# A change to a kernel

A Trainium2 kernel in raw Bass. Each change is traced through the code before it is run; then its result is given, and at the end why.

## The inputs

From the reference program:

~~~python
kernel_name = 'mk_perceiver_d2_seqx_r8_82b5a5'
~~~

The reference program's inputs, by name, type and shape:

~~~text
x: float32 [2, 128, 128]
ctx_1024: float32 [2, 2048, 128]
fside_BxSxS2_0: float32 [2, 128, 2048]
mask_1xSxS2_if1: int32 [1, 128, 2048]
mask_BxSxS2_ik1: int32 [2, 128, 2048]
L0_xattn_Wq: float32 [128, 128]
L0_xattn_bq: float32 [128]
L0_xattn_Wk: float32 [128, 128]
L0_xattn_bk: float32 [128]
L0_xattn_Wv: float32 [128, 128]
L0_xattn_bv: float32 [128]
L0_xattn_Wo: float32 [128, 128]
L0_xattn_bo: float32 [128]
L0_attn_W_write: float32 [128, 128]
L0_attn_W_read: float32 [128, 128]
L0_attn_decay: float32 []
L0_attn_log_alpha: float32 []
L0_ffn_w_gate: float32 [8, 128]
L0_ffn_w_fc: float32 [8, 64, 128]
L0_ffn_w_proj: float32 [8, 128, 64]
L1_xattn_wq_k: float32 [128, 128]
L1_xattn_wq_b: float32 [128]
L1_xattn_wk_k: float32 [128, 128]
L1_xattn_wk_b: float32 [128]
L1_xattn_wv_k: float32 [128, 128]
L1_xattn_wv_b: float32 [128]
L1_xattn_wo_k: float32 [128, 128]
L1_xattn_wo_b: float32 [128]
L1_attn_W_qkv: float32 [384, 128]
L1_attn_b_qkv: float32 [384]
L1_ffn_norm_g: float32 [128]
L1_ffn_norm_b: float32 [128]
L1_ffn_slot_g: float32 [128]
L1_ffn_slot_b: float32 [128]
L1_ffn_scale: float32 [1]
L1_ffn_slot_embeds: float32 [16, 64, 128]
L1_ffn_Wg: float32 [16, 128, 256]
L1_ffn_bg: float32 [16, 256]
L1_ffn_Wu: float32 [16, 128, 256]
L1_ffn_bu: float32 [16, 256]
L1_ffn_Wd: float32 [16, 256, 128]
L1_ffn_bd: float32 [16, 128]
~~~

## The kernel

This version passes the check below. Parts that the changes do not touch are left out, as marked.

~~~python
from contextlib import ExitStack
import concourse.bass as bass
from concourse import mybir
ALU = mybir.AluOpType
ACT = mybir.ActivationFunctionType
AX_X = mybir.AxisListType.X
F32 = mybir.dt.float32
BF16 = mybir.dt.bfloat16
I32 = mybir.dt.int32
B, N, D, T = 2, 128, 128, 2048
C = T // 128
HALF = T // 2
HEADS, DH = 16, 8
PARTS = 3
ROWS = PARTS * PARTS * DH
E0, I0 = 8, 64
E1, SLOTS, F1 = 16, 64, 256
NS = E1 * SLOTS
PAIRS = E1 // 2
EPS = 1e-5
MASKED = 1e9
CAUSAL = 1e30
FAR = 3e38
# ... lines 24 to 29 stand in the diff
S1_SCALE = float(DH) ** -0.5
# ... lines 31 to 37 stand in the diff
         ("wq1_b", 1), ("bq_self", 1), ("bk_self", 1), ("norm_g", 1), ("norm_b", 1), ("slot_g", 1), ("slot_b", 1), ("scale", 1))
SIGNALS = """
start_in first_in second_in third_in ctxt_in0 ctxt_in1 ctxr_in mask0_in mask1_in0 mask1_in1 g_in0 g_in1 slots_in wg_in wu_in wd_in bd_in
ones_set dve_chain pool_chain mask0_ready spread_ready
var_ready rstd_ready xn_ready xnt_psum xnt_ready
# ... lines 43 to 52 stand in the diff
ln_psum ln_max combine_exp ls_psum ls_max dispatch_exp dispatch_ready dt_psum dt_dve dt_act ct_psum ct_dve ct_act
sl_psum slots_ready g_psum u_psum gate_ready hmid_ready eo_psum eo_ready y_psum out_ready out_saved
""".split()
def columns(packed, names):
    views, at = {}, 0
# ... lines 58 to 61 left out
def build(nc, a, out, k_dram, q_dram):
    with ExitStack() as ctx:
        def sb(name, shape, dt=F32):
            return ctx.enter_context(nc.sbuf_tensor(name, shape, dt))
        s = {name: ctx.enter_context(nc.semaphore(name)) for name in SIGNALS}
        keys_in = [s[f"keys_in{i}"] for i in range(RING)]
        start = sb("start", [128, sum(n for _, n in START)])
        first = sb("first", [128, sum(n for _, n in FIRST)])
# ... lines 70 to 72 left out
        ident = w["ident"]
# ... lines 74 to 77 left out
        g_t = sb("g_t", [128, B, C, N])
# ... lines 79 to 83 left out
        lg = sb("lg", [128, 2, T])
        pg = sb("pg", [128, 2, T])
        pc = sb("pc", [128, 2, 512])
# ... lines 87 to 89 left out
        k_full = [pc[:, :, :].rearrange("p a n -> p (a n)"), se_t[:, :]]
        se = se_t[:, :].rearrange("p (k d) -> p k d", d=D)
        spread = sb("spread", [128, 4, 5 * PARTS * DH], BF16)
# ... lines 93 to 95 left out
        wd = g_t[:, :, :, :].rearrange("p b c n -> p (b c n)").rearrange("p (e k o) -> p e k o", e=E1, k=2)
        bd = kw[:, 2 * T:2 * T + PAIRS * D].rearrange("p (k o) -> p k o", k=PAIRS)
        weights = [t.rearrange("p (c h n) -> p c h n", c=C, h=2)
                   for t in (pg[:, :, :].rearrange("p a t -> p (a t)"), kw[:, 0:2 * T])]
        x = [w["x"].rearrange("p (b d) -> p b d", b=B)] + [sb(f"x{i}", [128, B, D])[:, :, :] for i in range(1, 6)]
        xb = sb("xb", [128, B, D])
        xn = sb("xn", [128, B, D])
        xnt = sb("xnt", [128, B, N + 2])
        stats = sb("stats", [128, 8, 6])
        mv = sb("mv", [128, 8, 2])
        ve = sb("ve", [128, 8])
# ... lines 107 to 112 stand in the diff
        q_split = sb("q_split", [128, PARTS, B * N], BF16)
        heads_sb = sb("heads_sb", [128, 256])
        cols = sb("cols", [128, 96])
        m0 = cols[:, 0:4]
        flag, nflag, bias0, m0c, den0, rinv0 = (cols[:, 4 + 2 * i:6 + 2 * i] for i in range(6))
# ... lines 118 to 126 left out
        den1 = sb("den1", [128, ITEMS])
        rinv1 = sb("rinv1", [128, ITEMS])
        router = sb("router", [128, 8, B * E0])
        versus = sb("versus", [128, 3, B * E0 * E0])
        ps = ctx.enter_context(nc.psum_tensor("ps", [128, 8, 512], F32))
        def wide(slot):
            return ps[:, 2 * slot:2 * slot + 2, :].rearrange("p a n -> p (a n)")
        combine = lg[:, 0, :].rearrange("p (b k n) -> p b k n", b=B, k=PAIRS)
        combine_t = lg[:, 1, :].rearrange("p (b k n) -> p b k n", b=B, k=PAIRS)
# ... lines 136 to 141 left out
        hid = lg[:, 0, 0:1024]
        hid_t = lg[:, 1, 0:1024].rearrange("p (b k n) -> p b k n", b=B, k=4)
# ... lines 144 to 147 left out
        def xt(b):
            return xnt[:, b, 1:N + 1]
# ... lines 150 to 152 left out
        def _(sp):
            sp.dma_start(start[:, :], a["start"]).then_inc(s["start_in"], 16)
            sp.dma_start(first[:, :], a["first"]).then_inc(s["first_in"], 16)
            sp.dma_start(ctx_t[:, 0, :], a["ctx_t"][:, 0, :]).then_inc(s["ctxt_in0"], 16)
            sp.dma_start(mask0.bitcast(I32), a["mask0"]).then_inc(s["mask0_in"], 16)
            sp.dma_start(ctx_t[:, 1, :], a["ctx_t"][:, 1, :]).then_inc(s["ctxt_in1"], 16)
            sp.dma_start(second[:, 0:sum(n for _, n in SECOND)], a["second"]).then_inc(s["second_in"], 16)
            sp.dma_start(ctx_r[:, :, :, :], a["ctx_r"]).then_inc(s["ctxr_in"], 16)
            sp.dma_start(third[:, :], a["third"]).then_inc(s["third_in"], 16)
            def load_mask(b):
                sp.dma_start(mask1[:, b, :].bitcast(I32), a["mask1"][:, b, :]).then_inc(s[f"mask1_in{b}"], 16)
            def load_group(b):
                sp.dma_start(g_t[:, b], a["g_t"][:, b]).then_inc(s[f"g_in{b}"], 16)
            def save_keys(b):
                sp.wait_ge(s["k_parts"], 2 * b + 2)
                for p in range(PARTS):
                    sp.dma_start(k_dram[b, :, p], k_parts[:, p, b, :]).then_inc(s[f"k_saved{b}"], 16)
            def load_keys(i):
                b, h = i // HEADS, i % HEADS
                if i >= RING:
                    sp.wait_ge(s["scores_psum"], 2 * (i - RING) + 2)
                sp.dma_start(keys[:, i % RING, :], k_dram[b, h].rearrange("p d t -> (p d) t").unsqueeze(0)
                             .to_broadcast([PARTS, PARTS * DH, T])).then_inc(keys_in[i % RING], 16)
# ... lines 176 to 178 left out
            sp.wait_ge(s["s0_masked"], 4)
            load_group(1)
            save_keys(0)
            sp.wait_ge(s["k_saved0"], 16 * PARTS)
# ... lines 183 to 185 left out
            def save_queries(b):
                for r in range(PARTS):
                    sp.dma_start(q_dram[r, b].rearrange("d h n -> h d n"), q_split[:, r, b * N:(b + 1) * N])                      .then_inc(s[f"q_saved{b}"], 16)
            def load_queries(b, heads, signal):
                sp.wait_ge(s[f"q_saved{b}"], 16 * PARTS)
                for r in range(PARTS):
                    sp.dma_start(queries[PARTS * DH * r:PARTS * DH * (r + 1), b, heads, :].rearrange("r h n -> r (h n)"),
                                 q_dram[r, b][:, heads].rearrange("d h n -> d (h n)").unsqueeze(0)
                                 .to_broadcast([PARTS, DH, (heads.stop - heads.start) * N])).then_inc(signal, 16)
            sp.wait_ge(s["q_parts"], PARTS)
# ... lines 196 to 198 left out
            sp.wait_ge(s["k_saved1"], 16 * PARTS)
            sp.wait_ge(s["vp_psum"], 4)
            sp.wait_ge(s["o0_psum"], 2)
# ... lines 202 to 206 left out
            for i in range(RING, ITEMS):
                load_keys(i)
                if i == RING:
                    load_queries(1, slice(0, HEADS), s["queries_in1"])
                if i % 3 == 0 and i // 3 - 2 < len(extra):
                    to, frm, signal = extra[i // 3 - 2]
                    if signal == "wd_in":
                        sp.wait_ge(s["pg_dve"], 2 * HEADS)
# ... lines 215 to 221 stand in the diff
            sp.wait_ge(s["out_saved"], 16)
        @block.gpsimd
        def _(pool):
            chain = [0]
            def link(ins):
                chain[0] += 1
                ins.then_inc(s["pool_chain"], 1)
                pool.wait_ge(s["pool_chain"], chain[0])
# ... lines 230 to 232 left out
            link(pool.memset(minus_half[:, :], -0.5))
            pool.memset(ones[:, :], 1.0).then_inc(s["ones_set"], 1)
            pool.memset(xnt[:, :, 0:1], 0.0).then_inc(s["ones_set"], 1)
            link(pool.memset(spread[:, :, :], 0.0))
            inverse_root(0)
            pool.wait_ge(s["mask0_in"], 16)
            pool.tensor_scalar(mask0, mask0.bitcast(I32), -MASKED, MASKED, ALU.mult, ALU.add).then_inc(s["mask0_ready"], 1)
            def split(kb):
# ... lines 241 to 243 left out
                pool.wait_ge(s["kp_copied"], kb + 1)
# ... lines 245 to 251 left out
            def bias_values(vb):
                b, half = vb // 2, vb % 2
                pool.wait_ge(s["v_copied"], vb + 1)
                rows = v[:, b, half * 8:half * 8 + 8, :]
                pool.tensor_tensor(rows, rows, w["wv1_b_rows"].unsqueeze(1).to_broadcast([128, 8, D]), ALU.add)\
                    .then_inc(s["v_ready"], 1)
            pool.wait_ge(s["third_in"], 16)
            pool.tensor_scalar(spread[:, :, 2 * PARTS * DH:3 * PARTS * DH].rearrange("q n (p d) -> q n p d", p=PARTS),
                               w["select"].rearrange("q (n d) -> q n d", n=4).unsqueeze(2)
                               .to_broadcast([128, 4, PARTS, DH]), 1.0, 0.0, ALU.mult, ALU.add).then_inc(s["spread_ready"], 1)
# ... lines 262 to 267 left out
            widen_mask(0)
            inverse_root(3)
            bias_values(0)
            bias_values(1)
# ... lines 272 to 278 stand in the diff
                for n, q in enumerate((1, 3)):
                    pool.wait_ge(s["pt_copied"], 2 * i + n + 1)
                    if n == 0 and i == 2:
                        pool.wait_ge(s["k_saved1"], 16 * PARTS)
                    if n == 0 and i % 2 == 0 and i >= 4:
                        pool.wait_ge(s["pv_psum"], i // 2 - 1)
                    pool.tensor_tensor(weights[i // 2 % 2][:, 4 * q:4 * q + 4, i % 2, :],
                                       pc[:, n, :].rearrange("p (c n) -> p c n", c=4), g_t[:, b, 4 * q:4 * q + 4, :], ALU.mult)\
                        .then_inc(s["pg_pool"], 1)
# ... lines 288 to 292 left out
        def _(act):
            act.wait_ge(s["first_in"], 16)
            act.activation(e1col, w["decay"], ACT.Exp, scale=-1.0).then_inc(s["decay_exp"], 1)
            act.wait_ge(s["decay_one"], 1)
            act.activation(lgam, e1col, ACT.Ln).then_inc(s["decay_log"], 1)
            act.activation(alpha, w["log_alpha"], ACT.Exp).then_inc(s["decay_exp"], 1)
            for b in range(B):
                act.wait_ge(s["s0_args"], b + 1)
                act.activation(lg[:, b, :], lg[:, b, :], ACT.Exp, bias=bias0[:, b:b + 1], scale=nflag[:, b:b + 1],
                               accum_out=den0[:, b:b + 1]).then_inc(s["s0_exp"], 1)
            act.wait_ge(s["second_in"], 16)
            act.wait_ge(s["decay_one"], 2)
            act.activation(w["steps"], w["steps"], ACT.Exp, scale=lgam).then_inc(s["decay_log"], 1)
            def copy_keys(kb):
                b, half = kb // 2, kb % 2
                act.wait_ge(s["kp_psum"], kb + 1)
                if kb >= 2:
                    act.wait_ge(s["k_parts"], kb - 1)
                act.activation(k_full[kb % 2], wide(kb % 2), ACT.Identity, bias=w["wk1_b"])
                act.activation(k_parts[:, 0, b, half * HALF:(half + 1) * HALF], wide(kb % 2), ACT.Identity,
                               bias=w["wk1_b"]).then_inc(s["kp_copied"], 1)
            def copy_values(vb):
                b, half = vb // 2, vb % 2
# ... lines 316 to 329 stand in the diff
                act.wait_ge(s["qr_psum"], g + 1)
                act.activation(queries[:, 0, 4 * g:4 * g + 4, :].rearrange("r h n -> r (h n)"), ps[0:ROWS, 4 + g, :],
                               ACT.Copy).then_inc(s["queries_ready"], 1)
            copy_queries(0)
            copy_queries(1)
            def exponentials(i):
                act.wait_ge(s["scores_masked"], 2 * i + 2)
                act.activation(ring[i % 3], ring[i % 3], ACT.Exp, bias=mn[:, 2 * (i % 3) + 1:2 * (i % 3) + 2],
                               scale=-1.0, accum_out=den1[:, i:i + 1]).then_inc(s["exp_ready"], 1)
            def copy_quarter(i, n):
# ... lines 340 to 346 stand in the diff
                    act.wait_ge(s["heads_psum"], g)
                act.activation(heads_sb[:, :], ps[:, 6, 0:256], ACT.Copy).then_inc(s["heads_copied"], 1)
            exponentials(0)
            for i in range(ITEMS):
                if i % 2 == 0 and i >= 4:
# ... lines 352 to 359 stand in the diff
            act.wait_ge(s["gain_ready"], 2)
            act.activation(se_t[:, :], wide(0), ACT.Identity, scale=sg, bias=sbias).then_inc(s["set_ready"], 1)
            act.wait_ge(s["k2_psum"], 1)
            act.activation(t1[:, :], ps[:, 5, 0:256], ACT.Identity, bias=w["bk_self"]).then_inc(s["k2_ready"], 1)
            for b in range(B):
                act.wait_ge(s["cs_masked"], b + 1)
                act.activation(lg[:, 0, b * N:(b + 1) * N], lg[:, 0, b * N:(b + 1) * N], ACT.Exp, bias=m2[:, b:b + 1],
# ... lines 367 to 373 left out
            for g in (2, 3):
                act.wait_ge(s["dt_psum"], g + 1)
                act.activation(dispatch_group(g), bank_group(g), ACT.Copy).then_inc(s["dt_act"], 1)
            for b in range(B):
                act.wait_ge(s["ln_max"], b + 1)
                act.activation(combine[:, b, :, :], wide(b).rearrange("p (k n) -> p k n", k=PAIRS), ACT.Exp,
                               bias=m_c[:, b:b + 1], accum_out=den_c[:, b:b + 1]).then_inc(s["combine_exp"], 1)
# ... lines 381 to 390 left out
            act.wait_ge(s["ct_psum"], 2)
            act.activation(combine_t[:, 1], wide(1).rearrange("p (k n) -> p k n", k=PAIRS), ACT.Copy).then_inc(s["ct_act"], 1)
# ... lines 393 to 395 left out
        def _(dve):
            chain = [0]
            def link(ins):
                chain[0] += 1
                ins.then_inc(s["dve_chain"], 1)
                dve.wait_ge(s["dve_chain"], chain[0])
            def step(ins):
                chain[0] += 1
                ins.then_inc(s["dve_chain"], 1)
            def normalise(xin, xout, k, between=None):
                for b in range(B):
                    step(dve.bn_stats(stats[:, b, :], xin[:, b, :]))
                dve.wait_ge(s["dve_chain"], chain[0])
                for b in range(B):
                    step(dve.bn_aggr(mv[:, b, :], stats[:, b, :]))
                dve.wait_ge(s["dve_chain"], chain[0])
# ... lines 412 to 416 left out
                for b in range(B):
                    dve.tensor_scalar(xout[:, b, :], xin[:, b, :], mv[:, b, 0:1], rstd[:, b:b + 1],
                                      ALU.subtract, ALU.mult).then_inc(s["xn_ready"], 1)
# ... lines 420 to 423 left out
            def fold_sources():
                dve.wait_ge(s["first_in"], 16)
                dve.tensor_tensor(t2[:, 0:1], w["bq"], w["bk"], ALU.mult).then_inc(s["fold_src"], 1)
                dve.tensor_scalar(wob[:, :], w["wo"], w["bv"], None, ALU.mult).then_inc(s["fold_src"], 1)
# ... lines 428 to 432 left out
            dve.wait_ge(s["decay_exp"], 1)
            dve.tensor_scalar(e1col, e1col, 1.0, None, ALU.add).then_inc(s["decay_one"], 1)
# ... lines 435 to 441 left out
            for b in range(B):
# ... lines 443 to 454 left out
                dve.scalar_tensor_tensor(out=bias0[:, o], in0=m0c[:, o], scalar=rowc[:, o], in1=f,
                                         op0=ALU.subtract, op1=ALU.mult).then_inc(s["s0_args"], 1)
            dve.wait_ge(s["decay_log"], 1)
            dve.tensor_scalar(lgam, lgam, -1.0, None, ALU.mult).then_inc(s["decay_one"], 1)
            link(dve.tensor_tensor(xb[:, :, :], x[0], w["bo_rows"].unsqueeze(1).to_broadcast([128, B, D]), ALU.add))
            link(dve.tensor_tensor(xb[:, :, :], xb[:, :, :],
                                   folds[:, 256:384].unsqueeze(1).to_broadcast([128, B, D]), ALU.add))
            for b in range(B):
# ... lines 463 to 466 left out
                link(dve.reciprocal(rinv0[:, b:b + 1], den0[:, b:b + 1]))
            def end_cross_attention(b):
                dve.wait_ge(s["y0_psum"], b + 1)
                link(dve.scalar_tensor_tensor(out=x[1][:, b, :], in0=ps[:, 7, b * N:(b + 1) * N],
                                              scalar=rinv0[:, b:b + 1], in1=xb[:, b, :], op0=ALU.mult, op1=ALU.add))
            for b in range(B):
                dve.wait_ge(s["o0_psum"], b + 1)
                dve.tensor_copy(t1[:, b * N:(b + 1) * N], ps[:, 6, b * N:(b + 1) * N]).then_inc(s["o0_ready"], 1)
                end_cross_attention(b)
            def zero_future():
                dve.wait_ge(s["decay_log"], 2)
# ... lines 478 to 490 stand in the diff
            link(dve.tensor_tensor(x[2][:, :, :], x[1][:, :, :], xb[:, :, :], ALU.add))
            normalise(x[2], xn, 2)
            keep_transpose(2)
            l, shifted, ex, rank, wts, gates = (router[:, i, :] for i in (0, 1, 2, 3, 4, 5))
# ... lines 495 to 497 left out
            def over_rest(t):
                return t.unsqueeze(2).to_broadcast([128, B, E0])
            dve.wait_ge(s["rl_psum"], 1)
            link(dve.tensor_copy(l, ps[:, 7, 0:16]))
            link(dve.tensor_reduce(top, by_batch(l), AX_X, ALU.max))
            dve.tensor_tensor(by_batch(shifted), by_batch(l), over_rest(top), ALU.subtract).then_inc(s["logits_max"], 1)
            me = by_batch(l).unsqueeze(3).to_broadcast([128, B, E0, E0])
            cube = [versus[:, i, :].rearrange("p (b e j) -> p b e j", b=B, e=E0) for i in range(3)]
            for b in range(B):
                other = by_batch(l)[:, b, :].unsqueeze(1).to_broadcast([128, E0, E0])
                link(dve.tensor_tensor(cube[0][:, b], other, me[:, b], ALU.is_gt))
                link(dve.tensor_tensor(cube[1][:, b], other, me[:, b], ALU.is_equal))
                link(dve.tensor_tensor(cube[1][:, b], cube[1][:, b], w["lower"].rearrange("p (e j) -> p e j", e=E0), ALU.mult))
            link(dve.tensor_tensor(versus[:, 2, :], versus[:, 0, :], versus[:, 1, :], ALU.add))
            link(dve.tensor_reduce(rank, versus[:, 2, :].rearrange("p (e j) -> p e j", j=E0), AX_X, ALU.add))
            dve.wait_ge(s["router_exp"], 1)
            link(dve.scalar_tensor_tensor(out=wts, in0=rank, scalar=1.5, in1=ex, op0=ALU.is_lt, op1=ALU.mult))
            link(dve.tensor_reduce(pair, by_batch(wts), AX_X, ALU.add))
# ... lines 516 to 529 stand in the diff
                dve.tensor_tensor(sbias, w["slot_b"], w["scale"], ALU.mult).then_inc(s["gain_ready"], 1)
            normalise(x[3], xn, 3, next_bias)
            keep_transpose(3)
            link(dve.tensor_tensor(xb[:, :, :], x[3][:, :, :], w["wo1_b_rows"].unsqueeze(1).to_broadcast([128, B, D]), ALU.add))
            dve.wait_ge(s["q1_psum"], 1)
            link(dve.tensor_scalar(t0[:, :], ps[:, 5, 0:256], w["wq1_b"], -S1_SCALE, ALU.add, ALU.mult))
            for p in range(PARTS - 1):
                dve.tensor_copy(q_split[:, p, :], t0[:, :]).then_inc(s["q_parts"], 1)
                dve.wait_ge(s["q_parts"], p + 1)
                if p == 0:
                    link(dve.tensor_tensor(t0[:, :], t0[:, :], q_split[:, p, :], ALU.subtract))
            dve.tensor_tensor(q_split[:, 2, :], t0[:, :], q_split[:, 1, :], ALU.subtract).then_inc(s["q_parts"], 1)
            def mask_scores(i, half):
                b, slot = i // HEADS, 2 * (i % 3) + half
                if i % HEADS == 0:
                    dve.wait_ge(s["mask1_ready"], b + 1)
                dve.wait_ge(s["scores_psum"], 2 * i + half + 1)
                if half == 0 and i >= 3:
                    dve.wait_ge(s["pt_psum"], 4 * (i - 2))
                if half:
                    dve.wait_ge(s["scores_masked"], 2 * i + 1)
                dve.tensor_tensor_reduce(ring[i % 3][:, half * HALF:(half + 1) * HALF], wide(half),
# ... lines 552 to 569 stand in the diff
                        dve.wait_ge(s["slots_in"], 16)
                    link(dve.bn_stats(stats[:, k, :], se[:, k, :]))
                    link(dve.bn_aggr(mv[:, k, :], stats[:, k, :]))
                    if k == 7:
                        dve.tensor_scalar(ve[:, :], mv[:, :, 1:2].rearrange("p b o -> p (b o)"), EPS, None, ALU.add)\
                           .then_inc(s["var_ready"], 1)
                elif k >= 10:
                    dve.wait_ge(s["rstd_ready"], 5)
                    for t in range(2 * (k - 10), 2 * (k - 10) + 2):
                        dve.tensor_scalar(se[:, t, :], se[:, t, :], mv[:, t, 0:1], rstd[:, t:t + 1],
                                          ALU.subtract, ALU.mult).then_inc(s["se_ready"], 1)
            mask_scores(0, 0)
            mask_scores(0, 1)
# ... lines 583 to 595 stand in the diff
            link(dve.reciprocal(rinv1[:, :], den1[:, :]))
            dve.wait_ge(s["heads_psum"], ITEMS // 2)
            dve.tensor_tensor(t0[:, :].rearrange("p (i d) -> p i d", d=DH), ps[:, 6, 256:512].rearrange("p (i d) -> p i d", d=DH),
                              rinv1[:, :].unsqueeze(2).to_broadcast([128, ITEMS, DH]), ALU.mult).then_inc(s["at_ready"], 1)
            dve.wait_ge(s["att_psum"], 1)
            dve.tensor_copy(t1[:, :], ps[:, 4, 0:256]).then_inc(s["att_ready"], 1)
            dve.wait_ge(s["wo_psum"], 1)
            link(dve.tensor_tensor(x[4][:, :, :].rearrange("p b d -> p (b d)"), ps[:, 5, 0:256],
                                   xb[:, :, :].rearrange("p b d -> p (b d)"), ALU.add))
# ... lines 605 to 607 left out
            dve.tensor_scalar(t0[:, :], ps[:, 7, 0:256], w["bq_self"], -S0_SCALE, ALU.add, ALU.mult).then_inc(s["q2_ready"], 1)
            dve.wait_ge(s["cs_psum"], 1)
            for b in range(B):
                dve.tensor_tensor_reduce(lg[:, 0, b * N:(b + 1) * N], ps[:, 4, b * N:(b + 1) * N], w["future"], 1.0, FAR,
                                         ALU.add, ALU.min, m2[:, b:b + 1]).then_inc(s["cs_masked"], 1)
            dve.wait_ge(s["v2_psum"], 1)
            dve.tensor_tensor(t2[:, :].rearrange("p (b n) -> p b n", b=B), ps[:, 3, 0:256].rearrange("p (b n) -> p b n", b=B),
                              w["bv_rows"].unsqueeze(1).to_broadcast([128, B, D]), ALU.add).then_inc(s["v2_ready"], 1)
            dve.wait_ge(s["pst_psum"], 1)
            dve.tensor_copy(t1[:, :], ps[:, 5, 0:256]).then_inc(s["pst_ready"], 1)
# ... lines 618 to 624 left out
            dve.tensor_scalar(t0[:, :], ps[:, 6, 0:256], w["norm_g"], w["norm_b"], ALU.mult, ALU.add).then_inc(s["xft_ready"], 1)
# ... lines 626 to 642 left out
            def combine_maximum(b):
                dve.wait_ge(s["ln_psum"], b + 1)
                dve.tensor_reduce(m_c[:, b:b + 1], wide(b), AX_X, ALU.max, negate=True).then_inc(s["ln_max"], 1)
# ... lines 646 to 653 left out
            for n in range(2):
                dve.wait_ge(s["sl_psum"], n + 1)
                dve.tensor_copy(slots_t[:, n * PAIRS:(n + 1) * PAIRS, :, :].rearrange("p e b n -> p b e n"),
                                wide(2 + n).rearrange("p (b e n) -> p b e n", b=B, e=PAIRS)).then_inc(s["slots_ready"], 1)
            dve.wait_ge(s["combine_exp"], 2)
            link(dve.reciprocal(rinv_c, den_c))
            dve.wait_ge(s["bd_in"], 16)
            def by_gate(e):
# ... lines 662 to 664 left out
                for k in range(2):
                    dve.wait_ge(s["gate_ready"], 2 * e + k + 1)
                    dve.scalar_tensor_tensor(out=hmid[:, e % 4, k, :], in0=ps[:, 6 + e % 2, k * 128:(k + 1) * 128],
                                             scalar=w["bu"][:, 2 * e + k:2 * e + k + 1], in1=gate_h[:, e % 2, k, :],
                                             op0=ALU.add, op1=ALU.mult).then_inc(s["hmid_ready"], 1)
            def add_down_bias(p):
                dve.wait_ge(s["eo_psum"], p + 1)
                if p >= 2:
# ... lines 673 to 682 stand in the diff
                by_gate(2 * p + 1)
            add_down_bias(PAIRS - 1)
            dve.wait_ge(s["y_psum"], PAIRS)
            for b in range(B):
                dve.scalar_tensor_tensor(out=x[4][:, b, :], in0=ps[:, b, 0:128], scalar=rinv_c[:, b:b + 1],
                                         in1=x[5][:, b, :], op0=ALU.mult, op1=ALU.add).then_inc(s["out_ready"], 1)
        @block.tensor
        def _(pe):
            mm, tp = pe.matmul, pe.transpose
            def transpose_rows(k, ready, src=xn):
                for b in range(B):
                    pe.wait_ge(s["xn_ready"], ready + b + 1)
                    ins = tp(ps[:, 6, b * N:(b + 1) * N], src[:, b, :], ident)
                ins.then_inc(s["xnt_psum"], 1)
            def keep_busy(n, bank):
                for _ in range(n):
                    mm(ps[:, bank, 0:128], ones[:, :], ones[:, :], start=True, stop=True)
# ... lines 700 to 708 left out
            mm(ps[:, 7, 386:387], ones[:, :], t2[:, 0:1], start=True, stop=True).then_inc(s["fold_psum"], 1)
# ... lines 710 to 714 left out
            mm(ps[:, 4, 0:256], folds[:, 0:128], xt2, start=True, stop=True).then_inc(s["qp_psum"], 1)
# ... lines 716 to 729 left out
            def project_keys(kb):
                b, half = kb // 2, kb % 2
                if kb < 2:
                    pe.wait_ge(s["s0_masked"], 3 + kb)
                else:
                    pe.wait_ge(s["kp_copied"], kb - 1)
# ... lines 736 to 739 left out
            def project_values(vb):
                b, half = vb // 2, vb % 2
                if vb < 2:
                    pe.wait_ge(s["kp_copied"], 3 + vb)
                else:
                    pe.wait_ge(s["v_copied"], vb - 1)
# ... lines 746 to 769 left out
            def project_context(b):
                pe.wait_ge(s["o0_ready"], b + 1)
                mm(ps[:, 7, b * N:(b + 1) * N], t1[:, b * N:(b + 1) * N], folds[:, 128:256], start=True, stop=True)\
# ... lines 773 to 779 left out
                weigh_context(0, q)
                transpose_first(1, q)
            project_context(0)
            for q in range(4):
# ... lines 784 to 794 stand in the diff
            ins.then_inc(s["st_psum"], 1)
# ... lines 796 to 806 stand in the diff
            pe.wait_ge(s["xnt_ready"], 3)
            for b in range(B):
                ins = mm(ps[:, 7, b * E0:(b + 1) * E0], xt(b), w["wgate_t"], start=True, stop=True)
            ins.then_inc(s["rl_psum"], 1)
            for b in range(B):
                ins = mm(ps[:, 4 + b, :], xt(b), w["wfc_t"], start=True, stop=True)
# ... lines 813 to 830 stand in the diff
            pe.wait_ge(s["third_in"], 16)
            mm(ps[:, 5, 0:256], w["wq1"], xt2, start=True, stop=True).then_inc(s["q1_psum"], 1)
            project_values(3)
            def spread_queries(g):
                rows = slice(32 * g, 32 * g + 32)
                for j in range(4):
                    for r in range(PARTS):
# ... lines 838 to 840 left out
                        ins = mm(ps[0:ROWS, 4 + g, j * N:(j + 1) * N], spread[rows, j, at:at + ROWS],
                                 q_split[rows, r, 0:N], start=(r == 0), stop=(r == PARTS - 1))
                ins.then_inc(s["qr_psum"], 1)
            def scores(i, half):
                b, h = i // HEADS, i % HEADS
                if half == 0:
# ... lines 847 to 851 left out
                    if i == HEADS // 2:
                        pe.wait_ge(s["queries_in0"], 16 * PARTS)
                    if i == HEADS:
                        pe.wait_ge(s["queries_in1"], 16 * PARTS)
                if i >= 1:
                    pe.wait_ge(s["scores_masked"], 2 * i + half - 1)
                for n in range(2):
                    at = half * HALF + n * 512
                    ins = mm(ps[:, 2 * half + n, :], queries[:, b, h, :], keys[:, i % RING, at:at + 512],
# ... lines 861 to 871 stand in the diff
                    c = 4 * q + n
                    ins = tp(ps[:, bank, n * 128:(n + 1) * 128], ring[i % 3][:, c * 128:(c + 1) * 128], ident)
                ins.then_inc(s["pt_psum"], 1)
            def weigh_values(g, q):
                i = 2 * g
                b, h = i // HEADS, i % HEADS
                if q == 0 and h == 0:
# ... lines 879 to 885 stand in the diff
                             weights[g % 2][:, c, :, :].rearrange("p h n -> p (h n)"), start=(q == 0), stop=(q == 3))
                if q == 3:
                    ins.then_inc(s["pv_psum"], 1)
            def gather_heads(g):
                pe.wait_ge(s["heads_copied"], g + 1)
                for n in range(2):
                    i = 2 * g + n
                    ins = mm(ps[:, 6, 256 + i * DH:256 + (i + 1) * DH], heads_sb[:, n * 128:(n + 1) * 128],
                             w["select"][:, (i % 4) * DH:(i % 4 + 1) * DH], start=True, stop=True)
                ins.then_inc(s["heads_psum"], 1)
# ... lines 896 to 946 left out
            mm(ps[:, 7, 0:256], w["wqkv_t"][:, 0:128], xt2, start=True, stop=True).then_inc(s["q2_psum"], 1)
            mm(ps[:, 5, 0:256], w["wqkv_t"][:, 128:256], xt2, start=True, stop=True).then_inc(s["k2_psum"], 1)
# ... lines 949 to 979 left out
            def transpose_dispatch(g):
                pe.wait_ge(s["dispatch_ready"], g + 1)
                for t in range(4):
                    ins = tp(ps[:, 4 + g, t * 128:(t + 1) * 128], dispatch_t[:, 4 * g + t, :], ident)
                ins.then_inc(s["dt_psum"], 1)
# ... lines 985 to 1005 left out
            def down(p):
# ... lines 1007 to 1009 left out
                for b in range(B):
                    for k in range(2):
                        for j in range(2):
                            e = 2 * p + j
                            ins = mm(ps[64 * j:64 * j + 64, 2 + p % 2, b * N:(b + 1) * N],
                                     hmid[:, e % 4, k, b * SLOTS:(b + 1) * SLOTS], wd[:, e, k, :], start=(k == 0), stop=(k == 1))
                ins.then_inc(s["eo_psum"], 1)
            def back(p):
                pe.wait_ge(s["eo_ready"], p + 1)
                for b in range(B):
                    ins = mm(ps[:, b, 0:128], combine_t[:, b, p, :], eo[:, p % 2, b, :], start=(p == 0), stop=(p == PAIRS - 1))
                ins.then_inc(s["y_psum"], 1)
            combine_logits(0)
            transpose_dispatch(0)
# ... lines 1024 to 1033 stand in the diff
                pe.wait_ge(s[name], 32)
# ... lines 1035 to 1048 stand in the diff
            down(0)
            up(3)
            for p in range(1, PAIRS):
                if p + 1 < PAIRS:
# ... lines 1053 to 1055 left out
                if p + 1 < PAIRS:
                    up(2 * p + 3)
            back(PAIRS - 1)
def kernel(**inputs):
# ... lines 1060 to 1069 left out
    e, o = np.arange(E0)[:, None], np.arange(E0)[None, :]
# ... lines 1071 to 1076 left out
    parts = {
        "ident": np.eye(128, dtype=f), "x": i["x"].transpose(1, 0, 2).reshape(N, B * D),
        "wq_t": i["L0_xattn_Wq"].T, "wk_t": i["L0_xattn_Wk"].T, "wv_t": i["L0_xattn_Wv"].T, "wo": i["L0_xattn_Wo"],
        "bo_rows": rows(i["L0_xattn_bo"]), "bq": col(i["L0_xattn_bq"]), "bk": col(i["L0_xattn_bk"]),
        "bv": col(i["L0_xattn_bv"]), "decay": rows(i["L0_attn_decay"]), "log_alpha": rows(i["L0_attn_log_alpha"]),
# ... lines 1082 to 1088 stand in the diff
        "wq1": i["L1_xattn_wq_k"], "wo1": i["L1_xattn_wo_k"], "wo1_b_rows": rows(i["L1_xattn_wo_b"]),
        "wqkv_t": i["L1_attn_W_qkv"].T, "bv_rows": rows(qkv_b[256:384]),
        "future": np.where(p > j, f(CAUSAL), f(0)).astype(f), "select": select.reshape(128, 4 * DH),
        "norm_g_rows": rows(i["L1_ffn_norm_g"]), "norm_b_rows": rows(i["L1_ffn_norm_b"]),
        "bg": i["L1_ffn_bg"].reshape(2 * E1, 128).T, "bu": i["L1_ffn_bu"].reshape(2 * E1, 128).T,
# ... lines 1094 to 1098 left out
    arrays = {
        "start": np.concatenate([parts[n] for n, _ in START], axis=1),
        "first": np.concatenate([parts[n] for n, _ in FIRST], axis=1),
        "second": np.concatenate([parts[n] for n, _ in SECOND], axis=1),
        "third": np.concatenate([parts[n] for n, _ in THIRD], axis=1),
        "ctx_t": c.transpose(2, 0, 1), "ctx_r": c.reshape(B, C, 128, D).transpose(2, 0, 1, 3),
        "g_t": i["fside_BxSxS2_0"].reshape(B, N, C, 128).transpose(3, 0, 2, 1),
# ... lines 1106 to 1123 left out
~~~

## The check

Each version is built for the chip and then run in the instruction-level simulator with its race detector on. The run must end, and the outputs must be finite and agree with the reference within bounds. A version can fail by a data race, a semaphore race, a deadlock, NaN or inf, wrong values, a read of memory that it has not written, or a refusal by the build. The simulator fills memory that was never written with NaN and refuses most reads of bytes that still belong to an earlier tile. The race detector takes semaphore waits and drains, with what follows from them, as order. Queue order serves between TensorE's matmuls and transposes, except in the row-tile case below; on another engine it does not order a compute instruction's write after an earlier compute instruction's read, whatever the distance. It also counts as data races, when nothing orders them, two engines on one PSUM bank and 32-partition quadrant, reads included; two matmuls from different row tiles of one tiling mode into one bank and quadrant; and two Pool instructions in which different Q7 cores both read or both write the same 16 partitions, the cores being counted from each operand's start partition. A wait on an engine's compute instruction covers its earlier compute instructions. Most reads of SBUF or PSUM bytes last written under another tensor's name are refused, padding included.

## Change 1, to the kernel above

~~~diff
--- before.py
+++ after.py
@@ -24,6 +24,8 @@
 ITEMS = B * HEADS
 WARM_UP = 10
 F0, F1, F2, F3, F4, F5 = 2,2,2,8,2,10
+QUARTER_BANKS = (4, 5, 4, 7)
+LATE = ITEMS - 2
 SE_ITEM = 18
 RING = 4
 S0_SCALE = float(D) ** -0.5
@@ -31,7 +33,7 @@
 START = (("ident", 128), ("x", B * D))
 FIRST = (("wq_t", 128), ("wk_t", 128), ("wv_t", 128), ("wo", 128), ("bo_rows", 128),
          ("bq", 1), ("bk", 1), ("bv", 1), ("decay", 1), ("log_alpha", 1), ("wk1_b", 1))
-SECOND = (("wk1", 128), ("wv1", 128), ("steps", 128), ("causal", 128), ("ww_t", 128), ("wr_t", 128),
+SECOND = (("wk1", 128), ("wv1", 128), ("steps", 128), ("causal", 128), ("ww", 128), ("wr_t", 128),
           ("wgate_t", E0), ("lower", E0 * E0), ("wfc_t", E0 * I0), ("wproj_t", E0 * I0))
 THIRD = (("wv1_b_rows", 128), ("wq1", 128), ("wo1", 128), ("wo1_b_rows", 128), ("wqkv_t", 384), ("bv_rows", 128), ("future", 128),
          ("select", 4 * DH), ("norm_g_rows", 128), ("norm_b_rows", 128), ("bg", 2 * E1), ("bu", 2 * E1),
@@ -43,10 +45,10 @@
 fold_src fold_psum fold_ready qp_psum qp_ready row_psum xb_ready
 mask1_ready s0_psum s0_masked s0_args s0_exp pt0_psum pt0_ready o0_psum o0_ready y0_psum x_ready
 kp_psum kp_copied k_parts k_saved0 k_saved1 keys_in0 keys_in1 keys_in2 keys_in3 vp_psum v_copied v_ready
-decay_exp decay_one decay_log v0_psum v0_ready st_psum sm_ready rd_psum rd_ready ro_psum
-h0_psum rl_psum logits_max router_exp gates_ready gelu0_ready hw_ready ht_psum ht_ready f0_psum
+decay_exp decay_one decay_log rw_psum rw_ready v0_psum v0_ready st_psum sm_ready ro_psum
+h0_psum rl_psum logits_max router_exp gates_ready gelu0_ready hw_ready ht_psum ht_dve ht_act f0_psum
 q1_psum q_parts qr_psum queries_ready q_saved0 q_saved1 queries_in0 queries_in1
-scores_psum scores_masked exp_ready pt_psum pt_copied pg_dve pg_pool pv_psum heads_copied heads_psum
+scores_psum scores_masked exp_ready pt_psum pt_copied pg_dve pg_pool pg_late pv_psum heads_copied heads_psum
 at_ready att_psum att_ready wo_psum
 q2_psum k2_psum v2_psum q2_ready k2_ready v2_ready gain_ready cs_psum cs_masked cs_exp pst_psum pst_ready ys_psum
 se_rstd se_ready se_psum set_ready xf_ready xft_ready
@@ -107,6 +109,7 @@
         rstd = sb("rstd", [128, 8])
         folds = sb("folds", [128, 388])
         wob = sb("wob", [128, 128])
+        write_read = sb("write_read", [128, 128])
         t0 = sb("t0", [128, B * N])
         t1 = sb("t1", [128, B * N])
         t2 = sb("t2", [128, B * N])
@@ -215,7 +218,7 @@
                         sp.wait_ge(s["pg_pool"], 2 * HEADS)
                     sp.dma_start(to, frm).then_inc(s[signal], 16)
             sp.wait_ge(s["pg_dve"], 2 * ITEMS)
-            sp.wait_ge(s["pg_pool"], 2 * ITEMS)
+            sp.wait_ge(s["pg_late"], 2 * (ITEMS - LATE))
             sp.dma_start(wd[:, half_e[1]], a["wd"][:, half_e[1]]).then_inc(s["wd_in"], 16)
             sp.wait_ge(s["out_ready"], 2)
             sp.dma_start(out.rearrange("b n d -> n b d"), x[4]).then_inc(s["out_saved"], 16)
@@ -272,7 +275,7 @@
             bias_values(2)
             bias_values(3)
             widen_mask(1)
-            for i in range(ITEMS):
+            for i in range(LATE):
                 b = i // HEADS
                 if i % HEADS == 0:
                     pool.wait_ge(s[f"g_in{b}"], 16)
@@ -316,14 +319,23 @@
                 act.wait_ge(s["vp_psum"], vb + 1)
                 act.activation(v[:, b, half * 8:half * 8 + 8, :].rearrange("p c d -> p (c d)"), wide(vb % 2), ACT.Copy)\
                    .then_inc(s["v_copied"], 1)
-            for kb in range(4):
-                copy_keys(kb)
+            copy_keys(0)
+            copy_keys(1)
+            act.wait_ge(s["rw_psum"], 1)
+            act.activation(write_read[:, :], ps[:, 5, 0:128], ACT.Copy).then_inc(s["rw_ready"], 1)
+            act.wait_ge(s["v0_psum"], 1)
+            act.activation(t0[:, :], ps[:, 7, 0:256], ACT.Copy).then_inc(s["v0_ready"], 1)
+            copy_keys(2)
+            copy_keys(3)
             act.wait_ge(s["logits_max"], 1)
             act.activation(router[:, 2, :], router[:, 1, :], ACT.Exp).then_inc(s["router_exp"], 1)
             act.wait_ge(s["h0_psum"], 1)
             act.activation(hid, ps[:, 4:6, :].rearrange("p a n -> p (a n)"), ACT.Gelu).then_inc(s["gelu0_ready"], 1)
-            for vb in range(3):
-                copy_values(vb)
+            copy_values(0)
+            copy_values(1)
+            act.wait_ge(s["ht_psum"], 2)
+            act.activation(lg[:, 1, 512:1024], ps[:, 7, :], ACT.Copy).then_inc(s["ht_act"], 1)
+            copy_values(2)
             act.activation(scratch, alpha, ACT.Exp)
             copy_values(3)
             def copy_queries(g):
@@ -340,7 +352,7 @@
                 act.wait_ge(s["pt_psum"], 4 * i + 2 * n + 2)
                 if i > 0:
                     act.wait_ge(s["pg_pool"], 2 * (i - 1) + n + 1)
-                act.activation(pc[:, n, :], ps[:, 7 if n else 5, :], ACT.Copy).then_inc(s["pt_copied"], 1)
+                act.activation(pc[:, n, :], ps[:, QUARTER_BANKS[2 * n + 1], :], ACT.Copy).then_inc(s["pt_copied"], 1)
             def copy_heads(g):
                 act.wait_ge(s["pv_psum"], g + 1)
                 if g:
@@ -352,8 +364,9 @@
                     copy_heads(i // 2 - 2)
                 if i + 1 < ITEMS:
                     exponentials(i + 1)
-                copy_quarter(i, 0)
-                copy_quarter(i, 1)
+                if i < LATE:
+                    copy_quarter(i, 0)
+                    copy_quarter(i, 1)
             copy_heads(ITEMS // 2 - 2)
             copy_heads(ITEMS // 2 - 1)
             act.wait_ge(s["se_psum"], 1)
@@ -478,13 +491,9 @@
                 link(dve.tensor_tensor(w["steps"], w["steps"], w["causal"], ALU.mult))
             normalise(x[1], xn, 1, zero_future)
             keep_transpose(1)
-            dve.wait_ge(s["v0_psum"], 1)
-            dve.tensor_copy(t0[:, :], ps[:, 7, 0:256]).then_inc(s["v0_ready"], 1)
             dve.wait_ge(s["st_psum"], 1)
             dve.tensor_tensor(t1[:, :].rearrange("p (b n) -> p b n", b=B), ps[:, 4, 0:256].rearrange("p (b n) -> p b n", b=B),
                               w["steps"].unsqueeze(1).to_broadcast([128, B, N]), ALU.mult).then_inc(s["sm_ready"], 1)
-            dve.wait_ge(s["rd_psum"], 1)
-            dve.tensor_copy(t2[:, :], ps[:, 5, 0:256]).then_inc(s["rd_ready"], 1)
             dve.wait_ge(s["ro_psum"], 1)
             link(dve.scalar_tensor_tensor(out=xb[:, :, :].rearrange("p b d -> p (b d)"), in0=ps[:, 6, 0:256], scalar=alpha,
                                           in1=xn[:, :, :].rearrange("p b d -> p (b d)"), op0=ALU.mult, op1=ALU.add))
@@ -516,14 +525,16 @@
             link(dve.reciprocal(pair, pair))
             link(dve.tensor_tensor(by_batch(gates), by_batch(wts), over_rest(pair), ALU.mult))
             dve.wait_ge(s["gelu0_ready"], 1)
-            dve.tensor_tensor(hid.rearrange("p (g i) -> p g i", i=I0), hid.rearrange("p (g i) -> p g i", i=I0),
-                              gates.unsqueeze(2).to_broadcast([128, B * E0, I0]), ALU.mult).then_inc(s["hw_ready"], 1)
-            for b in range(B):
-                dve.wait_ge(s["ht_psum"], b + 1)
-                dve.tensor_copy(lg[:, 1, b * 512:(b + 1) * 512], ps[:, 6 + b, :]).then_inc(s["ht_ready"], 1)
-            dve.wait_ge(s["f0_psum"], 1)
-            link(dve.tensor_tensor(x[3][:, :, :].rearrange("p b d -> p (b d)"), ps[:, 4, 0:256],
-                                   x[2][:, :, :].rearrange("p b d -> p (b d)"), ALU.add))
+            for b in range(B):
+                h = hid[:, b * 512:(b + 1) * 512].rearrange("p (g i) -> p g i", i=I0)
+                dve.tensor_tensor(h, h, gates[:, b * E0:(b + 1) * E0].unsqueeze(2).to_broadcast([128, E0, I0]), ALU.mult)\
+                   .then_inc(s["hw_ready"], 1)
+            dve.wait_ge(s["ht_psum"], 1)
+            dve.tensor_copy(lg[:, 1, 0:512], ps[:, 6, :]).then_inc(s["ht_dve"], 1)
+            for b in range(B):
+                dve.wait_ge(s["f0_psum"], b + 1)
+                step(dve.tensor_tensor(x[3][:, b, :], ps[:, 4 + b, 0:128], x[2][:, b, :], ALU.add))
+            dve.wait_ge(s["dve_chain"], chain[0])
             dve.wait_ge(s["third_in"], 16)
             def next_bias():
                 dve.tensor_tensor(sg, w["slot_g"], w["scale"], ALU.mult).then_inc(s["gain_ready"], 1)
@@ -552,18 +563,18 @@
                                          mask1[:, b, half * HALF:(half + 1) * HALF], 1.0,
                                          mn[:, slot - 1:slot] if half else FAR, ALU.add, ALU.min, mn[:, slot:slot + 1])\
                    .then_inc(s["scores_masked"], 1)
-            def by_group(i, n):
-                q = 2 * n
+            def by_group(i, q):
                 if i % HEADS == 0:
                     dve.wait_ge(s[f"g_in{i // HEADS}"], 16)
                 dve.wait_ge(s["pt_psum"], 4 * i + q + 1)
-                if n == 0 and i == 2:
+                if q == 0 and i == 2:
                     dve.wait_ge(s["k_saved1"], 16 * PARTS)
-                if n == 0 and i % 2 == 0 and i >= 4:
+                if q == 0 and i % 2 == 0 and i >= 4:
                     dve.wait_ge(s["pv_psum"], i // 2 - 1)
                 dve.tensor_tensor(weights[i // 2 % 2][:, 4 * q:4 * q + 4, i % 2, :],
-                                  ps[:, 4, :].rearrange("p (c n) -> p c n", c=4), g_t[:, i // HEADS, 4 * q:4 * q + 4, :], ALU.mult)\
-                   .then_inc(s["pg_dve"], 1)
+                                  ps[:, QUARTER_BANKS[q], :].rearrange("p (c n) -> p c n", c=4),
+                                  g_t[:, i // HEADS, 4 * q:4 * q + 4, :], ALU.mult)\
+                   .then_inc(s["pg_late" if q % 2 else "pg_dve"], 1)
             def slot_embeddings(k):
                 if k < 8:
                     if k == 0:
@@ -583,13 +594,15 @@
             mask_scores(1, 0)
             mask_scores(1, 1)
             for n in range(2):
-                by_group(0, n)
+                by_group(0, 2 * n)
                 mask_scores(2, n)
             for i in range(1, ITEMS):
                 for n in range(2):
                     if i + 2 < ITEMS:
                         mask_scores(i + 2, n)
-                    by_group(i, n)
+                    by_group(i, 2 * n)
+                    if i >= LATE:
+                        by_group(i, 2 * n + 1)
                 if i >= SE_ITEM:
                     slot_embeddings(i - SE_ITEM)
             dve.wait_ge(s["exp_ready"], ITEMS)
@@ -673,10 +686,10 @@
                     dve.wait_ge(s["y_psum"], p - 1)
                 dve.tensor_tensor(eo[:, p % 2], ps[:, 2 + p % 2, 0:256].rearrange("p (b n) -> p b n", b=B),
                                   bd[:, p, :].unsqueeze(1).to_broadcast([128, B, D]), ALU.add).then_inc(s["eo_ready"], 1)
+            dve.wait_ge(s["ct_psum"], 1)
+            dve.tensor_copy(combine_t[:, 0], wide(0).rearrange("p (k n) -> p k n", k=PAIRS)).then_inc(s["ct_dve"], 1)
             by_gate(0)
             by_gate(1)
-            dve.wait_ge(s["ct_psum"], 1)
-            dve.tensor_copy(combine_t[:, 0], wide(0).rearrange("p (k n) -> p k n", k=PAIRS)).then_inc(s["ct_dve"], 1)
             for p in range(1, PAIRS):
                 by_gate(2 * p)
                 add_down_bias(p - 1)
@@ -784,11 +797,13 @@
                 weigh_context(1, q)
             project_keys(1)
             project_context(1)
+            mm(ps[:, 5, 0:128], w["ww"], w["wr_t"], start=True, stop=True).then_inc(s["rw_psum"], 1)
             project_keys(2)
             transpose_rows(1, 2)
             pe.wait_ge(s["xnt_ready"], 2)
-            for b in range(B):
-                ins = mm(ps[:, 7, b * N:(b + 1) * N], xt(b), w["ww_t"], start=True, stop=True)
+            pe.wait_ge(s["rw_ready"], 1)
+            for b in range(B):
+                ins = mm(ps[:, 7, b * N:(b + 1) * N], xt(b), write_read[:, :], start=True, stop=True)
             ins.then_inc(s["v0_psum"], 1)
             for b in range(B):
                 ins = mm(ps[:, 4, b * N:(b + 1) * N], xnt[:, b, 0:N], xt(b), start=True, stop=True)
@@ -796,11 +811,7 @@
             pe.wait_ge(s["v0_ready"], 1)
             pe.wait_ge(s["sm_ready"], 1)
             for b in range(B):
-                ins = mm(ps[:, 5, b * N:(b + 1) * N], t0[:, b * N:(b + 1) * N], t1[:, b * N:(b + 1) * N], start=True, stop=True)
-            ins.then_inc(s["rd_psum"], 1)
-            pe.wait_ge(s["rd_ready"], 1)
-            for b in range(B):
-                ins = mm(ps[:, 6, b * N:(b + 1) * N], t2[:, b * N:(b + 1) * N], w["wr_t"], start=True, stop=True)
+                ins = mm(ps[:, 6, b * N:(b + 1) * N], t1[:, b * N:(b + 1) * N], t0[:, b * N:(b + 1) * N], start=True, stop=True)
             ins.then_inc(s["ro_psum"], 1)
             project_keys(3)
             transpose_rows(2, 4)
@@ -813,18 +824,18 @@
             ins.then_inc(s["h0_psum"], 1)
             project_values(0)
             project_values(1)
-            pe.wait_ge(s["hw_ready"], 1)
-            for b in range(B):
+            for b in range(B):
+                pe.wait_ge(s["hw_ready"], b + 1)
                 for k in range(4):
                     at = b * 512 + k * 128
                     ins = tp(ps[:, 6 + b, k * 128:(k + 1) * 128], lg[:, 0, at:at + 128], ident)
                 ins.then_inc(s["ht_psum"], 1)
             for b in range(B):
-                pe.wait_ge(s["ht_ready"], b + 1)
+                pe.wait_ge(s["ht_act" if b else "ht_dve"], 1)
                 for k in range(4):
-                    ins = mm(ps[:, 4, b * N:(b + 1) * N], hid_t[:, b, k, :], w["wproj_t"][:, k * 128:(k + 1) * 128],
+                    ins = mm(ps[:, 4 + b, 0:N], hid_t[:, b, k, :], w["wproj_t"][:, k * 128:(k + 1) * 128],
                              start=(k == 0), stop=(k == 3))
-            ins.then_inc(s["f0_psum"], 1)
+                ins.then_inc(s["f0_psum"], 1)
             project_values(2)
             transpose_rows(3, 6)
             pe.wait_ge(s["xnt_ready"], 4)
@@ -861,11 +872,13 @@
                              start=True, stop=True)
                 ins.then_inc(s["scores_psum"], 1)
             def transpose_quarter(i, q):
-                bank = (4, 5, 4, 7)[q]
+                bank = QUARTER_BANKS[q]
                 if q == 0:
                     pe.wait_ge(s["exp_ready"], i + 1)
                 if bank == 4 and (i or q):
                     pe.wait_ge(s["pg_dve"], 2 * i + q // 2)
+                elif bank != 4 and i > LATE:
+                    pe.wait_ge(s["pg_late"], 2 * (i - 1 - LATE) + q // 2 + 1)
                 elif bank != 4 and i:
                     pe.wait_ge(s["pt_copied"], 2 * (i - 1) + q // 2 + 1)
                 for n in range(4):
@@ -879,7 +892,12 @@
                     pe.wait_ge(s["v_ready"], 2 * b + 2)
                 if q == 0 and g:
                     pe.wait_ge(s["heads_copied"], g)
-                pe.wait_ge(s["pg_pool" if q % 2 else "pg_dve"], 2 * (i + 1) + q // 2 + 1)
+                if q % 2 == 0:
+                    pe.wait_ge(s["pg_dve"], 2 * (i + 1) + q // 2 + 1)
+                elif i < LATE:
+                    pe.wait_ge(s["pg_pool"], 2 * (i + 1) + q // 2 + 1)
+                else:
+                    pe.wait_ge(s["pg_late"], 2 * (i + 1 - LATE) + q // 2 + 1)
                 for j in range(4):
                     c = 4 * q + j
                     ins = mm(ps[32 * j:32 * j + 32, 6, 0:256], v[:, b, c, 32 * (h // 4):32 * (h // 4) + 32],
@@ -1024,10 +1042,10 @@
             transpose_dispatch(1)
             combine_logits(1)
             transpose_dispatch(2)
+            transpose_dispatch(3)
             pe.wait_ge(s["xf_ready"], 1)
             pe.wait_ge(s["dt_dve"], 2)
             fill_slots(0)
-            transpose_dispatch(3)
             pe.wait_ge(s["dt_act"], 2)
             fill_slots(1)
             for name in ("wg_in", "wu_in", "wd_in"):
@@ -1035,14 +1053,14 @@
             pe.wait_ge(s["slots_ready"], 1)
             up_gate(0)
             up_gate(1)
+            pe.wait_ge(s["combine_exp"], 2)
+            for b in range(B):
+                for k in range(PAIRS):
+                    ins = tp(ps[:, 2 * b + k // 4, (k % 4) * 128:(k % 4 + 1) * 128], combine[:, b, k, :], ident)
+                ins.then_inc(s["ct_psum"], 1)
             pe.wait_ge(s["slots_ready"], 2)
             up_linear(0)
             up_linear(1)
-            pe.wait_ge(s["combine_exp"], 2)
-            for b in range(B):
-                for k in range(PAIRS):
-                    ins = tp(ps[:, 2 * b + k // 4, (k % 4) * 128:(k % 4 + 1) * 128], combine[:, b, k, :], ident)
-                ins.then_inc(s["ct_psum"], 1)
             up(2)
             pe.wait_ge(s["ct_dve"], 1)
             pe.wait_ge(s["ct_act"], 1)
@@ -1082,7 +1100,7 @@
         "wk1": i["L1_xattn_wk_k"], "wk1_b": col(i["L1_xattn_wk_b"]), "wv1": i["L1_xattn_wv_k"],
         "wv1_b_rows": rows(i["L1_xattn_wv_b"]),
         "steps": np.maximum(p - 1 - j, 0).astype(f), "causal": (p > j).astype(f),
-        "ww_t": i["L0_attn_W_write"].T, "wr_t": i["L0_attn_W_read"].T,
+        "ww": i["L0_attn_W_write"], "wr_t": i["L0_attn_W_read"].T,
         "wgate_t": i["L0_ffn_w_gate"].T, "lower": rows((o < e).astype(f).reshape(-1)),
         "wfc_t": i["L0_ffn_w_fc"].reshape(E0 * I0, D).T,
         "wproj_t": i["L0_ffn_w_proj"].transpose(0, 2, 1).reshape(4, 128, D).transpose(1, 0, 2).reshape(128, 4 * D),
~~~

### Trace

1. Inventory in diff order.
- Constants: `QUARTER_BANKS = (4, 5, 4, 7)`, `LATE` = 30. Parameter `ww_t` becomes `ww`, untransposed.
- Semaphores: adds rw_psum, rw_ready, ht_dve, ht_act, pg_late. Drops rd_psum, rd_ready, ht_ready.
- SBUF `write_read` is added, [128,128] F32.
- SP: the last wd load waits `pg_late` 4 in place of `pg_pool` 64.
- Pool: the item loop stops at 30.
- ACT: copies bank 5 to `write_read` and bank 7 to t0 between keys 1 and 2. Copies bank 7 to the upper half of `hid_t` between values 1 and 2. Quarter copies only for i < 30.
- DVE: loses the v0 and rd copies, splits the gating and the x[3] add by batch, takes odd quarters for items 30 and 31, and copies ct before `by_gate(0)`.
- PE: rw matmul to bank 5, a shorter read chain, f0 in banks 4 and 5, new late waits, earlier `transpose_dispatch(3)`, earlier ct transposes.

2. Algebra of the linear layer. Before, v0 = xn·Wwriteᵀ, rd = v0ᵀ·t1, ro = rdᵀ·Wreadᵀ = t1ᵀ·v0·Wreadᵀ. Now `mm(..., w["ww"], w["wr_t"])` gives Wwriteᵀ·Wreadᵀ, since the stationary operand is transposed by the matmul. t0 = xn times that, and the last matmul has t1 stationary and t0 moving, so t1ᵀ·t0. The values agree apart from rounding. Widths and the packed name agree in SECOND and `parts`.

3. Can the rw path race or lock? PE writes bank 5 after `project_context(1)`; the transposed probabilities of the first attention have been consumed by then, as far as the printed calls tell. ACT reads it after `rw_psum` 1. PE waits `rw_ready` 1 before reading `write_read`, and the next bank 5 write (h0) follows that wait. ACT needs kp_psum 2, rw_psum 1, then v0_psum 1. PE issues project_keys(1), rw, project_keys(2) (needs kp_copied 1), then v0. Nothing on PE before v0 needs copy_keys(2). project_keys(3) needs kp_copied 2, already given by copy_keys(1). No cycle.

4. t0 now has ACT as writer. Earlier t0 accesses lie behind PE's wait on xnt_ready 2, which precedes v0_psum. PE waits `v0_ready` 1 before ro. DVE rewrites t0 only after q1_psum, later on PE. Bank 7 is rewritten by rl after PE passed v0_ready. Bank 6 for ro: its transpose was read before xnt_ready 2. Bank 4: sm_ready 1. The removed t2 copy has no printed reader left.

5. Expert layer. Batch b of `hid` is columns 512b to 512b+511, eight groups of 64, and `gates[:, b*8:(b+1)*8]` matches the old (b e) order. PE waits hw_ready b+1 and writes bank 6+b. DVE reads bank 6 at ht_psum 1 while PE writes bank 7, a different bank. ACT reads bank 7 at ht_psum 2 and writes `lg[:, 1, 512:1024]`, exactly hid_t batch 1. PE waits ht_dve or ht_act before each batch.

6. Is ACT's position before copy_values(2) a lock? ht_psum 2 follows project_values(0) and (1), which need kp_copied 3 and 4. project_values(2) comes after f0 and needs v_copied 1, from copy_values(0). The order is satisfiable.

7. f0: each batch has its own bank with start at k=0 and stop at k=3. Bank 4+b was read by Gelu; gelu0_ready reaches PE through DVE and hw_ready. The increment moved into the loop, so f0_psum reaches 2, as `b + 1` wants. DVE's `step` pair is followed by a wait on chain[0], so x[3] is complete before normalise. q1 in bank 5 waits xnt_ready 4, behind the DVE read.

8. Late items. DVE order for 30: q 0, 1, 2, 3, giving pg_late 1 and 2; for 31, 3 and 4. transpose_quarter(30,1) waits pt_copied 59 and (30,3) waits 60, both from item 29's copies. (31,1) waits pg_late 1, (31,3) waits 2: correct. Bank 4 at (31,0) waits pg_dve 62 = items 0 to 30. weigh_values(14,1) waits pg_pool 59 and (14,3) 60, which is 2·30. weigh_values(15,1) waits pg_late 3, (15,3) 4. A middle one, g=7: pg_pool 31 and 32, unchanged.

9. Could by_group(30,1) before by_group(30,2) lock? It needs pt_psum 122, whose transpose needs only pt_copied 59. (30,2) needs pg_dve 61, the first DVE product of item 30. No cycle. Reuse of weights[1] for group 15: DVE waits pv_psum 14 at i=30, q=0, before its odd quarters as well. That also orders the writes after Pool's group 13 writes, through PE. PSUM with one tensor input is legal for DVE, and the g_t operand is in SBUF.

10. Does SP's new wait cover Pool's reads of g_t in item 29? pg_late 4 implies pt_psum 128. Up to there ACT's copies imply pg_pool 58 only; pg_pool 59 and 60 are waited on by PE in weigh_values(14, ·). The order holds if those waits precede transpose_quarter(31,3) on PE. The PE loop is in left-out lines. The printed users (copy_heads lagging two groups, the pv_psum wait at the next group but one) fit weighing of group 14 within items 30 and 31. Only its last quarter being issued after the last transpose would leave the DMA unordered with Pool. This stays a possible gap, not a shown one.

11. Tail. transpose_dispatch(3) writes bank 7 and waits dispatch_ready 4. It moves ahead of fill_slots(0), whose output is read from wide(2), banks 4 and 5. fill_slots(1) still follows dt_act 2. The moved ct transposes write banks 0 to 3 after combine_exp 2. DVE's ct copy waits ct_psum 1, which PE reaches without by_gate. up_linear(0) still waits slots_ready 2, satisfied by DVE before the ct copy. Banks 2 and 3 are reused by down after ct_act.

12. Space grows 512 bytes per partition; the total cannot be formed. Semaphores grow by two.

13. Weighing: values, counts and slots agree. The riskiest new access is the last wd DMA over g_t against Pool's item 29. Its closing line is `pe.wait_ge(s["pg_pool"], 2 * (i + 1) + q // 2 + 1)` for group 14, provided PE reaches it before the final transpose. A pass is the forecast, with a data race as the remaining risk.

Verdict before the run: it passes the check (chance of passing: 73 in 100).

### Result

The version failed with a data race.

~~~text
RaceCondition: Single-core race (core 0)
WRITE(g_t) without proper synchronization with prior op READ(g_t) which is Pool instruction #94, but this WRITE is only synchronized with Pool instructions through #93. The current op is SDMA packets on HWDGE queue of SP (qSPDynamicHW) engines 0,1,2,3,4,5,6,7,8,9,10,11,12,13,14,15 (#69 on engine 0).
Prior Instruction I-360 :  PL TensorTensor wait:S[pt_copied]>=60 out=[dt.float32@pg_set+3200:[[4096, 128], [256, 4], [1, 128]]] in=[dt.float32@pc_set+512:[[1024, 128], [1, 512]], dt.float32@g_t_set+3584:[[4096, 128], [1, 512]]] op=AluOpType.mult  update:S[pg_pool]++1
Current Instruction I-163 :  SP DMACopy wait:S[pg_late]>=4 out=[dt.float32@g_t_set+2048:[[4096, 128], [1, 2048]]] in=[dt.float32@in_wd_set+2048:[[4096, 128], [1, 2048]]] queue=qSPDynamicHW mode=Copy oob_is_err=True cce_op=AluOpType.bypass single_packet=False ant_dge_precooked=True  update:S[wd_in]+=16
~~~

## Trying a fix

Step 10 found this gap. SP DMA #69 waits `pg_late` 4, while Pool #94, item 29's last product, signals `pg_pool` 60. The run shows SP ordered only through Pool #93. SP has to wait for 2 * LATE itself, beside the late count that covers DVE's odd quarters.

~~~diff
--- before.py
+++ after.py
@@ -219,4 +219,5 @@
                     sp.dma_start(to, frm).then_inc(s[signal], 16)
             sp.wait_ge(s["pg_dve"], 2 * ITEMS)
+            sp.wait_ge(s["pg_pool"], 2 * LATE)
             sp.wait_ge(s["pg_late"], 2 * (ITEMS - LATE))
             sp.dma_start(wd[:, half_e[1]], a["wd"][:, half_e[1]]).then_inc(s["wd_in"], 16)
~~~

Pool makes two increments for each of 30 items, so `pg_pool` ends at 60 and the new wait is met exactly by instruction #94. It needs nothing from the final `wd` load, so no cycle appears. `pg_dve` 64 and `pg_late` 4 still cover DVE's reads of `g_t`. No memory or semaphore is added. The remaining risk is a second fault in the rearranged tail, which the first may have hidden. Chance of passing: 86 in 100.

The patched version passed the check.

The run confirms that the added wait for `pg_pool` 60 orders the last `wd` load after Pool's last read of `g_t`, and that no second fault lay behind it in this check; the patched version was not run on a chip. The patch cures the fault. It gives up only the overlap of that load with Pool's remaining product and keeps the whole change. The printed code shows no other place to mend.

## Why change 1 failed

The rule is that a DMA which overwrites part of a buffer must be ordered after every engine's last read of the old contents of those bytes, and `wd` is a view of `g_t`. Before the change, `sp.wait_ge(s["pg_pool"], 2 * ITEMS)` on SP did this for Pool directly. The Trainium skill's overview (The Big Picture) calls unsynchronised concurrent access to the same memory a real hazard. A chip could therefore multiply by `wd` bytes if Pool lagged. How often that would happen is not run.

The trace in hindsight. Step 10 reached the exact pair and kept it as a possible gap, but leaned on the argument that the printed users "fit weighing of group 14 within items 30 and 31". Those users do not require it. `pv_psum` at i = 30 is waited to `i // 2 - 1` = 14, which is groups 0 to 13. The loop's last `copy_heads(i // 2 - 2)` is group 13, and `copy_heads(ITEMS // 2 - 2)`, group 14, comes after the loop. So no printed wait on the way to `pg_late` 4 is shown to ask for Pool's 60th increment.

Step 13 named `pe.wait_ge(s["pg_pool"], 2 * (i + 1) + q // 2 + 1)` as the closing line "provided PE reaches it before the final transpose", an untested condition, and forecast a pass on it. The run shows that the condition fails for the last quarter; its weighing is therefore issued after the last transpose, in lines left out. The patched version no longer depends on it.

The other counts, such as 59 and 60 for group 14 and `pt_psum` 122, hold on a recount.

To carry over. When a tail of one engine's work moves to another engine under a new semaphore, check each wait on the old count that guarded a buffer overwrite. The new count, or another wait of the overwriting engine, must imply the old engine's last access to those bytes through a chain of waits or drains, or the old semaphore must still be waited to the count which that access signals.
